# A change to a kernel

A Trainium2 kernel in raw Bass. Each change is traced through the code before it is run; then its result is given, and at the end why.

## The inputs

The reference program's inputs, by name, type and shape:

~~~text
x: float32 [8, 1024, 128]
adj: int32 [8, 1024, 1024]
L0_gnn_W: float32 [128, 128]
L0_gnn_a: float32 [256, 1]
L0_ffn_gamma: float32 [128]
L0_ffn_beta: float32 [128]
L0_ffn_Wr: float32 [128, 8]
L0_ffn_br: float32 [8]
L0_ffn_W1: float32 [8, 128, 256]
L0_ffn_b1: float32 [8, 256]
L0_ffn_W2: float32 [8, 256, 128]
L0_ffn_b2: float32 [8, 128]
L1_gnn_a0: float32 [128]
L1_gnn_a1: float32 [128]
L1_gnn_a2: float32 [128]
L1_gnn_a3: float32 [128]
L1_ffn_Wr: float32 [128, 8]
L1_ffn_br: float32 [8]
L1_ffn_W1: float32 [8, 128, 128]
L1_ffn_b1: float32 [8, 128]
L1_ffn_g1: float32 [8, 128]
L1_ffn_be1: float32 [8, 128]
L1_ffn_m1: float32 [8, 128]
L1_ffn_v1: float32 [8, 128]
L1_ffn_W2: float32 [8, 128, 128]
L1_ffn_b2: float32 [8, 128]
L1_ffn_g2: float32 [8, 128]
L1_ffn_be2: float32 [8, 128]
L1_ffn_m2: float32 [8, 128]
L1_ffn_v2: float32 [8, 128]
L1_ffn_Wo: float32 [8, 128, 128]
L1_ffn_bo: float32 [8, 128]
~~~

## The kernel

This version passes the check below. Parts that the changes do not touch are left out, as marked.

~~~python
from contextlib import ExitStack
from itertools import accumulate
import concourse.bass as bass
from concourse import mybir
F32 = mybir.dt.float32
BF16 = mybir.dt.bfloat16
I32 = mybir.dt.int32
ALU = mybir.AluOpType
ACT = mybir.ActivationFunctionType
AX_X = mybir.AxisListType.X
P = 128
HALF = 512
# ... lines 13 to 27 left out
    def end(self, turns):
        assert self.n == self.per, (self.n, self.per)
        self.base, self.n = self.start + turns * self.per, 0
def wait(eng, sem, value):
    if not isinstance(value, int) or value > 0:
        eng.wait_ge(sem, value)
def reached(n, k):
    return not isinstance(n, int) or n >= k
def program(nc, x, adj, p, out):
    B, N, D = x.shape
    NT = N // P
    E = p["L0_ffn_W1"].shape[0]
    HID = p["L0_ffn_W1"].shape[2]
    HC = HID // P
    assert D == P and N == 2 * HALF and HID == 2 * P and E * HID == 2 * N and E * P == N and N == NT * P
    with ExitStack() as whole:
        sems = []
        def sem(name):
            sems.append(name)
            return whole.enter_context(nc.semaphore(name))
        def sb(name, shape, dt=F32, ctx=whole):
            return ctx.enter_context(nc.sbuf_tensor(name, shape, dt))
        X = sb("X", [P, B * N])
# ... lines 51 to 58 stand in the diff
        order = sb("order", [P, E])
        WIDE = P + 2 + E
        Wg = sb("Wg", [P, WIDE])
        gb = sb("gb", [P, 2])
        W1 = sb("W1", [P, E * HID])
        W2 = sb("W2", [P, E * HC * P])
        Wr0 = sb("Wr0", [P, E])
        br0 = sb("br0", [P, E])
        b20 = sb("b20", [P, E * P])
        V1 = sb("V1", [P, E * P])
        V2 = sb("V2", [P, E * P])
        Vo = sb("Vo", [P, E * P])
        Wr1 = sb("Wr1", [P, E])
        br1 = sb("br1", [P, E])
        bo1 = sb("bo1", [E, P])
        names = ([("L0_ffn_b1", E * HC), ("L0_ffn_gamma", 1), ("L0_ffn_beta", 1)]
                 + [(f"L1_gnn_a{k}", 1) for k in range(4)]
                 + [(f"L1_ffn_{n}", E) for n in ("b1", "g1", "be1", "m1", "v1", "b2", "g2", "be2", "m2", "v2")])
        at, R = {}, 0
        for n, rows in names:
            at[n] = R
            R += rows
        prow = sb("prow", [R, P])
# ... lines 82 to 102 left out
            src = p[n]
            if n == "L0_ffn_b1":
                src = src.rearrange("e (c h) -> (e c) h", h=P)
            elif k == 1:
                src = src.rearrange("(o h) -> o h", o=1)
            loads.append((prow[at[n]:at[n] + k, :], src))
        with ExitStack() as ctx:
            A12 = sb("A12", [P, 2 * P], ctx=ctx)
            products = sb("products", [P, P], ctx=ctx)
            gat_loaded, cstep = sem("gat_loaded"), sem("const_step")
            block = ctx.enter_context(nc.Block())
            @block.sync
            def _(sp):
                sp.dma_start(X[:, 0:N].rearrange("p (t d) -> p t d", t=NT),
                             x[0].rearrange("(t p) d -> p t d", p=P)).then_inc(x_first, 16)
                sp.dma_start(Wg[:, 0:P], p["L0_gnn_W"]).then_inc(gat_loaded, 16)
                sp.dma_start(A12[:, :], p["L0_gnn_a"].rearrange("k o -> o k").to_broadcast([P, 2 * P])
                             ).then_inc(gat_loaded, 16)
                sp.dma_start(Wr0[:, :], p["L0_ffn_Wr"]).then_inc(gat_loaded, 16)
                sp.dma_start(br0[:, :], p["L0_ffn_br"].rearrange("(o e) -> o e", o=1).to_broadcast([P, E])
                             ).then_inc(gat_loaded, 16)
                for k, n in enumerate(("gamma", "beta")):
                    sp.dma_start(gb[:, k:k + 1], p[f"L0_ffn_{n}"].rearrange("(h o) -> h o", o=1)).then_inc(gat_loaded, 16)
# ... lines 126 to 132 stand in the diff
                    c.next()
                pool.wait_ge(cstep, c.now())
                for tile, fill in ((ident, 1.0), (identb, 1.0), (blockI, BLOCKED)):
# ... lines 136 to 142 stand in the diff
                    pool.wait_ge(cstep, c.next())
            @block.vector
            def _(dve):
                dve.wait_ge(gat_loaded, 96)
                nc.vector.tensor_scalar(Wg[:, P + 2:WIDE], Wr0[:, :], gb[:, 0:1], None, ALU.mult).then_inc(gat_loaded, 1)
                for k in range(2):
                    nc.vector.tensor_tensor_reduce(products[:, :], Wg[:, 0:P], A12[:, k * P:(k + 1) * P], 1.0, 0.0, ALU.mult,
                                                   ALU.add, Wg[:, P + k:P + k + 1]).then_inc(gat_loaded, 1)
                    dve.wait_ge(gat_loaded, 98 + k)
        def hold(eng, s, value):
            eng.wait_ge(s, value)
            eng.sem_inc(held, 1)
        def ln_stats(dve, b, ST, MV, stepsem, step, mv_ready):
            for t in range(NT):
                i = nc.vector.bn_stats(ST[:, t, :], X[:, bass.ds(b * N + t * P, P)])
            i.then_inc(stepsem, 1)
            hold(dve, stepsem, step.next())
            for t in range(NT):
                i = nc.vector.bn_aggr(MV[:, t, :], ST[:, t, :])
            i.then_inc(mv_ready, 1)
        def ln_root(pool, b, MV, RS, stepsem, step, mv_ready, rs_ready):
            pool.wait_ge(mv_ready, b + 1)
            nc.gpsimd.tensor_tensor(RS[:, 0, :], MV[:, :, 1], eps8, ALU.add).then_inc(stepsem, 1)
# ... lines 166 to 181 left out
        SEATS = B * N + BLOCK
        SPARE = E * SEATS
        sorted_x = nc.dram_tensor("sorted_x", [E * SEATS + BLOCK, P], F32).ap()
        sorted_y = nc.dram_tensor("sorted_y", [NB * BLOCK, P], F32).ap()
        assert P % E == 0 and P // E * BLOCK >= B * N
        zero = sb("zero", [P, BLOCK])
        sent, tail_rows = [sem(f"b_sent{q}") for q in range(2)], sem("b_tail_rows")
        SENT_LOW, SENT_ALL = (B // 2 - 1) * EACH, B // 2 * EACH
        XTN = sb("XTN", [P, B * N])
        FT = sb("FT", [P, N])
        early = sem("early")
        yb_stored = [sem(f"bb_yb_stored{q}") for q in range(2)]
        a0 = pcol[:, at["L1_gnn_a0"]:at["L1_gnn_a0"] + 1]
        mask0 = XTN[:, 0:2 * N].bitcast(BF16)
        x0t, x0ta = XTN[:, 2 * N:3 * N], XTN[:, 3 * N:4 * N]
        y0, y1 = (XTN[:, n * N:(n + 2) * N].rearrange("p (k d) -> p k d", d=P) for n in (6, 4))
        EARLY, RING = 12, 8
        TAKEN, TO_READY, UNTIL_READY = 5, 10, 11
        with ExitStack() as ctx:
            def tile(name, shape, dt=F32):
                return sb(name, shape, dt, ctx)
            ADJ = XTN[:, :].bitcast(I32).rearrange("p (t n) -> p t n", t=NT)
            HELD = NT * N // 2
# ... lines 205 to 211 stand in the diff
            XN, XNT = FT, tile("XNT", [P, N])
            H = tile("H", [P, 2, NT, WIDE])
# ... lines 214 to 220 stand in the diff
            EL, XR = Vo, [V1, V2]
            XG, STD = tile("XG", [P, 3, NT, E]), tile("STD", [P, NT])
            LG, Q, OH1, OH2, L2, SEAT = (tile(n, [P, NT, E]) for n in ("LG", "Q", "OH1", "OH2", "L2", "SEAT"))
            m1, m2, k1, dd, ex, s1 = (tile(n, [P, NT]) for n in ("m1", "m2", "k1", "dd", "ex", "s1"))
# ... lines 225 to 231 stand in the diff
            pf, ef, used, got, rel = (tile(n, [P, 1]) for n in ("pf", "ef", "used", "got", "rel"))
            ubf, below = tile("ubf", [P, 1], BF16), tile("below", [P, E], BF16)
            taken, rest = tile("taken", [P, 1]), tile("rest", [P, 1])
            within, upto_k = tile("within", [P, 2]), tile("upto_k", [1, 2])
            stored_by, until, UNTIL = tile("stored_by", [1, 2, NB + 1]), tile("until", [1, 2, 2]), tile("UNTIL", [1, 4], I32)
            pick8, full = tile("pick8", [P, E]), tile("full", [P, 1])
            jrow, dest = tile("jrow", [P, 1]), tile("dest", [P, 1])
            tail, koff, kspare = tile("tail", [1, E], I32), tile("koff", [1, NB]), tile("kspare", [1, NB])
            var, half, diff, prod = (tile(n, [P, 2 * E]) for n in ("bn_var", "bn_half", "bn_diff", "bn_prod"))
            lcol, lone = tile("lcol", [P, 1]), tile("lone", [1, 1])
            T = [ctx.enter_context(nc.psum_tensor(f"T{i}", [P, N], F32)) for i in range(2)]
            O = ctx.enter_context(nc.psum_tensor("O", [P, N], F32))
            M = [ctx.enter_context(nc.psum_tensor(f"M{i}", [P, HALF], F32)) for i in range(2)]
            F1T = M[1][:, :].bitcast(BF16)
            mv_ready, xn_ready, dstep, pstep, kept, looked, spread_ready, xr_ready = (sem("a_" + n) for n in (
                "mv_ready", "xn_ready", "dve_step", "pool_step", "kept", "looked", "spread_ready", "xr_ready"))
            xnt_ps, xnt_ready, elt_ps, x_added = ([sem(f"a_{n}{h}") for h in range(2)] for n in (
                "xnt_ps", "xnt_ready", "elt_ps", "x_added"))
            h_ps, h_ready = ([sem(f"a_{n}{k}") for k in range(3)] for n in ("h_ps", "h_ready"))
            root_ready, g_ps, g_ready, f2_ready, f1t_ps, f1r_ready, nm_ready, t_ready, r4_ready, y_ready, pr_ready = (
                sem("a_" + n) for n in ("root_ready", "g_ps", "g_ready", "f2_ready", "f1t_ps", "f1r_ready", "nm_ready", "t_ready", "r4_ready",
                                        "y_ready", "pr_ready"))
            hs_ready, pv_done, ex_ready, el_ready = (sem("a_" + n) for n in ("hs_ready", "pv_done", "ex_ready", "el_ready"))
# ... lines 255 to 273 left out
            bN, bU, bY = ([t[:, h * HALF:(h + 1) * HALF] for h in range(2)] for t in (T[0], T[1], O))
# ... lines 275 to 383 left out
            def _(pool):
                g_ = nc.gpsimd
                steps, consts = Count(), Count()
                def op(f, *a, **k):
                    f(*a, **k).then_inc(cstep, 1)
                    pool.wait_ge(cstep, consts.next())
                def norm(b):
                    pool.wait_ge(mv_ready, b + 1)
                    g_.tensor_tensor(ROOT[:, b % 2, :], SPREAD[:, b % 2, :], half8, ALU.pow).then_inc(pstep, 1)
# ... lines 393 to 395 left out
                    for t in range(NT):
                        i = g_.tensor_scalar(XN[:, t * P:(t + 1) * P], rows(b, t), LESS[:, b % 2, t:t + 1], ROOT[:, b % 2, t:t + 1],
                                            ALU.add, ALU.mult)
                    i.then_inc(xn_ready, 1)
                def root_r(b):
                    pool.wait_ge(spread_ready, b + 1)
                    g_.tensor_tensor(ROOT_R[:, b % 2, :], SPREAD_R[:, b % 2, :], half8, ALU.pow).then_inc(root_ready, 1)
                def norm_r(b):
                    pool.wait_ge(root_ready, b + 1)
                    if b >= 2:
                        pool.wait_ge(sent[b % 2], b // 2 * EACH)
                    for t in range(NT):
                        i = g_.tensor_scalar(XR[b % 2][:, t * P:(t + 1) * P], rows(b, t), LESS_R[:, b % 2, t:t + 1],
                                            ROOT_R[:, b % 2, t:t + 1], ALU.add, ALU.mult)
                    i.then_inc(xr_ready, 1)
                def send(b, kts):
                    for kt in kts:
                        if kt == 0:
                            pool.wait_ge(xr_ready, b + 1)
                            pool.wait_ge(at_ready, b + 1)
                        t = kt % NT
                        g_.indirect_dma_start(sorted_x, bass.IndirectOffsetOnAxis(ap=AT_I[b % 2][:, kt:kt + 1], axis=0),
                                             XR[b % 2][:, t * P:(t + 1) * P], None).then_inc(sent[b % 2], 16)
                g_.memset(XNT[:, 0:P], 1.0 / P).then_inc(g_ready, 1)
                norm(0)
# ... lines 421 to 427 stand in the diff
                op(g_.iota, ik[:, :], [[1, NB]], base=0, channel_multiplier=0)
                g_.tensor_copy(pf[:, :], ip[:, :]).then_inc(masks, 1)
                g_.tensor_copy(kth[:, :], ik[:, :]).then_inc(masks, 1)
                for g in range(G):
                    b, c = g // NT, g % NT
                    sending = b - 2 - (c == 0)
                    if sending == LAST - 2:
                        pool.wait_ge(t_ready, g + 1)
                        if c <= NT // 2:
                            send(sending, range(4 * c - 4, 4 * c))
                    elif sending >= 0:
                        pool.wait_ge(t_ready, g + 1)
                        k = (c - 1) % NT
                        send(sending, (2 * k, 2 * k + 1))
                    if c == 1 and b + 2 < B:
                        norm(b + 2)
                    if c == 5 and b >= 1:
                        root_r(b - 1)
                        norm_r(b - 1)
                    if c == 7 and b == 1:
                        pool.wait_ge(half_ready, 1)
                        pool.wait_ge(var_ready, 2)
                        g_.tensor_tensor(var[:, :], var[:, :], half[:, :], ALU.pow).then_inc(half_ready, 1)
                def send_pair(b, k):
                    send(b, (2 * k, 2 * k + 1))
                def gather(b, t):
                    for k in range(2):
                        col = b * 2 * NT + k * NT + t
                        g_.indirect_dma_start((y0, y1)[b][:, k * NT + t, :], None, sorted_y,
# ... lines 457 to 474 left out
                g_.tensor_tensor(RS0[:, 0, :], MV0[:, :, 1], eps8, ALU.add).then_inc(x0_done, 1)
                pool.wait_ge(x0_done, X0_MEANS + 1)
                g_.tensor_tensor(RS0[:, 1, :], RS0[:, 0, :], half8, ALU.pow).then_inc(x0_done, 1)
# ... lines 478 to 486 left out
            def _(pe):
                def turn_x(b, h):
# ... lines 489 to 494 left out
                    elif b >= 1:
                        pe.wait_ge(f1r_ready, b)
                        if b == 3:
                            pe.wait_ge(pcol_step, 2)
                    for t in range(4 * h, 4 * h + 4):
                        i = pe.transpose(M[h][:, t % 4 * P:(t % 4 + 1) * P], XN[:, t * P:(t + 1) * P], ident[:, :])
# ... lines 501 to 512 left out
                def turn_f1(b):
# ... lines 514 to 516 left out
                    for t in range(NT):
                        i = pe.transpose(F1T[0:3, t * P:(t + 1) * P], F3[:, t, :], identb[:, :])
                    i.then_inc(f1t_ps, 1)
                def turn_el(b, h):
# ... lines 521 to 529 left out
                    for t in range(4 * h, 4 * h + 4):
                        i = pe.transpose(M[h][:, t % 4 * P:(t % 4 + 1) * P], EL[:, t * P:(t + 1) * P], ident[:, :])
# ... lines 532 to 534 left out
                    for t in tiles:
                        i = pe.matmul(M[0][:, t * E:(t + 1) * E], EL[:, t * P:(t + 1) * P], Wg[:, P + 2:WIDE], start=True, stop=True)
                    if tiles[-1] == NT - 1:
                        i.then_inc(lg_ps, 1)
                def rank(b):
                    pe.wait_ge(ch_ready, b + 1)
                    RK = M[0]
                    pe.matmul(RK[:, 0:(NT + 1) * E], before[:, :], CH[:, :, :], start=True, stop=False)
                    for t in range(NT):
                        later = NT - t
                        i = pe.matmul(RK[:, (t + 1) * E:(NT + 1) * E].rearrange("p (l e) -> p l e", e=E), ones[:, :],
                                      CH[:, t:t + 1, :].to_broadcast([P, later, E]), start=False, stop=(t == NT - 1))
                    i.then_inc(rk_ps, 1)
                def logits(g):
                    b, c = g // NT, g % NT
                    if c == 0:
                        pe.wait_ge(f1r_ready, b + 1)
                    if g >= 2:
                        pe.wait_ge(y_ready, g - 1)
                    t = T[g % 2]
                    for h in range(2):
                        for r in range(4 * h, 4 * h + 4):
                            if c == 0:
# ... lines 558 to 564 stand in the diff
                    b, c = g // NT, g % NT
                    pe.wait_ge(hs_ready, g + 1)
                    for h in halves:
# ... lines 568 to 574 stand in the diff
                pe.matmul(M[0][:, 0:E], XNT[:, 0:P], Wg[:, P + 2:WIDE], start=True, stop=True)
                pe.matmul(M[0][:, E:2 * E], XNT[:, P:2 * P], Wr0[:, :], start=True, stop=True).then_inc(g_ps, 1)
                pe.wait_ge(g_ready, 3)
                for h in range(2):
                    turn_x(0, h)
                for k in range(3):
                    project(0, k)
                turn_f1(0)
                for g in range(G):
                    b, c = g // NT, g % NT
                    logits(g)
                    if c == 1 and b < LAST:
                        for h in range(2):
                            turn_x(b + 1, h)
                    if c == 2 and b < LAST:
                        for k in range(2):
                            project(b + 1, k)
                    if c == 3 and b < LAST:
                        project(b + 1, 2)
                    if c == 4 and b >= 1:
                        for h in range(2):
                            turn_el(b - 1, h)
                    if c == 5 and b >= 1:
# ... lines 598 to 600 left out
                    if c == 7 and b == 1:
                        pe.wait_ge(f1r_ready, 3)
                        pe.wait_ge(par_loaded, 16 * len(loads))
                        pe.transpose(M[1][:, 0:R], prow[:, :], ident[0:R, 0:R]).then_inc(pcol_step, 1)
# ... lines 605 to 609 left out
                    if b == LAST and c == 1:
                        pe.wait_ge(table_step, 1)
                        pe.matmul(M[1][:, 0:1], before[:, :], ubf[:, :], start=True, stop=True).then_inc(table_step, 1)
# ... lines 613 to 620 left out
                def turn(k):
# ... lines 622 to 624 left out
                    for t in range(4):
                        j = pe.transpose(bN[k % 2][:, t * P:(t + 1) * P], XB[:, k % 3, t, :], ident[:, :])
# ... lines 627 to 651 left out
                def turn_x0(h):
                    pe.wait_ge(x0_done, X0_NORM)
                    pe.wait_ge(table_step, TO_READY)
                    for t in range(4 * h, 4 * h + 4):
                        j = pe.transpose(XP[h][:, t % 4 * P:(t % 4 + 1) * P], FT[:, t * P:(t + 1) * P], ident[:, :])
                    j.then_inc(x0_done, 1)
                def turn_largest():
                    pe.wait_ge(x_added[1], B)
                    pe.wait_ge(largest_step, 1)
                    pe.transpose(PL[0:1, 0:P], lcol[:, :], ident[:, :]).then_inc(largest_step, 1)
                def rank_blocks():
                    pe.wait_ge(table_step, TAKEN + 1)
                    pe.matmul(TB[:, 0:1], before[:, :], ubf[:, :], start=True, stop=True)
                    pe.matmul(TB[:, 1:1 + E], ones[:, :], below[:, :], start=True, stop=True).then_inc(table_step, 1)
# ... lines 666 to 700 left out
            def _(act):
# ... lines 702 to 736 left out
                def grown(b):
                    if b >= 1:
                        act.wait_ge(lg_ps, b)
                    for h in range(2):
                        act.wait_ge(pv_done, 2 * (b + 1) * NT - 1 + h)
                        nc.scalar.activation(EL[:, h * HALF:(h + 1) * HALF], O[:, h * HALF:(h + 1) * HALF], ACT.Exp,
# ... lines 743 to 835 left out
            def _(dve):
                step = Count()
                v = nc.vector
                def op(f, *a, **k):
                    f(*a, **k).then_inc(dstep, 1)
                    dve.wait_ge(dstep, step.next())
# ... lines 842 to 866 left out
                        dve.wait_ge(x_added[h], b + 1)
                    moments(b)
                    if b >= 2:
                        dve.wait_ge(xr_ready, b - 1)
                    v.tensor_scalar(LESS_R[:, b % 2, :], MV[:, :, 0], -1.0, None, ALU.mult)
                    v.tensor_scalar(SPREAD_R[:, b % 2, :], MV[:, :, 1], 1.0 + EPS, EPS * EPS, ALU.mult, ALU.add
                                    ).then_inc(spread_ready, 1)
                def parts(b):
                    for k in range(3):
                        dve.wait_ge(h_ready[k], b + 1)
                    if b >= 1:
                        dve.wait_ge(f1t_ps, b)
                    q = b % 2
                    op(v.tensor_copy, F3[:, :, 0], H[:, q, :, P])
                    op(v.tensor_tensor, FR[:, :], H[:, q, :, P], F3[:, :, 0], ALU.subtract)
                    op(v.tensor_copy, F3[:, :, 1], FR[:, :])
                    v.tensor_tensor(F3[:, :, 2], FR[:, :], F3[:, :, 1], ALU.subtract)
                    if b >= 2:
                        dve.wait_ge(r4_ready, (b - 1) * NT)
                    v.tensor_scalar(F2[:, q, :], H[:, q, :, P + 1], 4.0, None, ALU.mult).then_inc(f2_ready, 1)
                    op(v.tensor_tensor, STD[:, :], SPREAD[:, q, :], ROOT[:, q, :], ALU.mult)
                    v.tensor_tensor(XG[:, b % 3, :, :], H[:, q, :, P + 2:WIDE], wide(STD[:, :]), ALU.mult)
                def copy_f1(b):
# ... lines 890 to 896 stand in the diff
                        dve.wait_ge(pv_done, 2 * (g - 3))
                    v.tensor_tensor_reduce(Y[:, g % 4, :], T[g % 2][:, :], R4[:, g % 2, :], -SLOPE, 3.0e38, ALU.add,
                                           ALU.min, NMX[:, g % 4:g % 4 + 1]).then_inc(y_ready, 1)
                def share(g):
                    b, c = g // NT, g % NT
                    dve.wait_ge(pr_ready, g + 1)
                    op(v.reciprocal, RZ[:, g % 4:g % 4 + 1], Z[:, g % 4:g % 4 + 1])
                    if g >= 3:
                        dve.wait_ge(pv_done, 2 * (g - 2))
                    v.tensor_scalar(HS[:, g % 3, :], H[:, b % 2, c, 0:P], RZ[:, g % 4:g % 4 + 1], None, ALU.mult
                                    ).then_inc(hs_ready, 1)
                def elu(b):
                    for h in range(2):
                        dve.wait_ge(ex_ready, 2 * b + h + 1)
                        el = EL[:, h * HALF:(h + 1) * HALF]
                        v.scalar_tensor_tensor(out=el, in0=el, scalar=1.0, in1=O[:, h * HALF:(h + 1) * HALF], op0=ALU.min,
                                               op1=ALU.max).then_inc(el_ready, 1)
                def add(b):
                    for h in range(2):
                        dve.wait_ge(elt_ps[h], b + 1)
                        xb = X[:, b * N + h * HALF:b * N + (h + 1) * HALF]
                        v.scalar_tensor_tensor(out=xb, in0=M[h][:, :], scalar=-1.0, in1=xb, op0=ALU.add,
                                               op1=ALU.add).then_inc(x_added[h], 1)
# ... lines 920 to 963 left out
                def block_rows():
                    dve.wait_ge(masks, 2)
                    op(v.tensor_reduce, mine[:, :], ident[:, :].rearrange("p (j e) -> p e j", e=E), AX_X, ALU.add)
# ... lines 967 to 1027 left out
                        op(v.tensor_scalar, stored_by[:, b, 0:NB], kth[0:1, :], upto_k[:, b:b + 1], 16.0, ALU.is_lt, ALU.mult)
                    op(v.tensor_reduce, until[:, :, :], stored_by[:, :, :].rearrange("p b (k q) -> p b q k", q=2), AX_X, ALU.add)
                    v.tensor_copy(UNTIL[:, :], until[:, :, :].rearrange("p b q -> p (b q)")).then_inc(table_step, 1)
                def largest():
                    dve.wait_ge(largest_step, 2)
                    op(v.tensor_reduce, lone[:, :], PL[0:1, 0:P], AX_X, ALU.max)
                    v.tensor_scalar(flag[:, :], lone[:, :], 0.0, None, ALU.is_gt)
                def col(n):
                    return pcol[:, at[f"L1_ffn_{n}"]:at[f"L1_ffn_{n}"] + E]
                def variances():
                    dve.wait_ge(pcol_step, 1)
                    v.tensor_copy(pcol[:, :], M[1][:, 0:R]).then_inc(pcol_step, 1)
                    dve.wait_ge(pcol_step, 2)
                    for k in range(2):
                        v.tensor_scalar(var[:, k * E:(k + 1) * E], col(f"v{k + 1}"), BN_EPS, None, ALU.add).then_inc(var_ready, 1)
                def batch_norms():
                    dve.wait_ge(half_ready, 2)
                    for k in range(2):
                        u, w = diff[:, k * E:(k + 1) * E], prod[:, k * E:(k + 1) * E]
                        s, t = bn[:, 2 * k * E:(2 * k + 1) * E], bn[:, (2 * k + 1) * E:(2 * k + 2) * E]
                        op(v.tensor_tensor, u, col(f"b{k + 1}"), col(f"m{k + 1}"), ALU.subtract)
                        op(v.tensor_tensor, s, col(f"g{k + 1}"), var[:, k * E:(k + 1) * E], ALU.mult)
                        op(v.tensor_tensor, w, u, s, ALU.mult)
# ... lines 1051 to 1057 stand in the diff
                v.memset(stored_by[:, :, :], 0.0)
                dve.wait_ge(x_first, 16)
                stats(0)
                dve.wait_ge(g_ps, 1)
                v.tensor_tensor(Wg[:, P + 2:WIDE], Wg[:, P + 2:WIDE], M[0][:, 0:E], ALU.subtract)
                v.tensor_tensor(br0[:, :], br0[:, :], M[0][:, E:2 * E], ALU.add).then_inc(g_ready, 1)
                for t in range(NT):
                    convert(0, t)
                dve.wait_ge(x_second, 16)
                stats(1)
                parts(0)
                copy_f1(0)
                for g in range(G):
                    b, c = g // NT, g % NT
                    if c == 3 and b >= 1:
                        elu(b - 1)
                    shift(g)
                    if g >= 1:
                        share(g - 1)
                    if c == 0 and b >= 2:
                        seat(b - 2)
                        if b == LAST:
                            full_blocks()
# ... lines 1081 to 1230 left out
        def edge_attention(kinds, ctx, pre):
            def tile(name, shape, dt=F32):
                return sb(pre + name, shape, dt, ctx)
# ... lines 1234 to 1248 left out
            O = ctx.enter_context(nc.psum_tensor(pre + "O", [P, HALF], F32))
            M = ctx.enter_context(nc.psum_tensor(pre + "M", [P, HALF], F32))
# ... lines 1251 to 1317 left out
            def _(pe):
                def turn_x(b, h, second=False):
# ... lines 1320 to 1324 left out
                    for t in range(4):
                        i = pe.transpose(M[:, t * P:(t + 1) * P], XN[:, bass.ts(4 * h + t, P)], ident[:, :])
                    i.then_inc(xt_ps, 1)
                def turn_next(b, h, turned):
# ... lines 1329 to 1333 left out
                    for t in range(4):
                        i = pe.transpose(M[:, t * P:(t + 1) * P], XNN[:, bass.ts(4 * h + t, P)], ident[:, :])
                    i.then_inc(nt_ps, 1)
                def scores(b, r):
                    g = b * NT + r
                    hold(pe, made, g + 1)
                    for k in range(K):
# ... lines 1341 to 1343 left out
                        for h in range(2):
                            pe.matmul(t[:, h * HALF:(h + 1) * HALF], AK[:, r % 2, k, :],
                                      XT[:, bass.ds((b % 2) * N + h * HALF, HALF)], start=True, stop=False)
                            i = pe.matmul(t[:, h * HALF:(h + 1) * HALF], blockI[:, :], NK[:, r % 2, k, h * HALF:(h + 1) * HALF],
                                          start=False, stop=True)
                        i.then_inc(t_ready, 1)
                def turn_p(b, r):
                    pe.wait_ge(pr_ready, b * NT + r + 1)
                    for h in range(2):
                        wait(pe, tp_read[h], b * NT + r)
                        for c in range(4):
                            i = pe.transpose(TP[h][:, c * P:(c + 1) * P], PR[:, r % 2, (4 * h + c) * P:(4 * h + c + 1) * P],
                                             ident[:, :])
                        i.then_inc(tp_ps[h], 1)
                def attend(b, r):
# ... lines 1359 to 1361 left out
                    for h in range(2):
                        hold(pe, tp_read[h], b * NT + r + 1)
                        for c in range(4 * h, 4 * h + 4):
                            i = pe.matmul(O[:, 0:P], PT[:, r % 2, c * P:(c + 1) * P], XB[:, bass.ds((b % 2) * N + c * P, P)],
# ... lines 1366 to 1448 left out
            def _(dve):
# ... lines 1450 to 1486 left out
                def add(b, r):
# ... lines 1488 to 1492 left out
                    nc.vector.scalar_tensor_tensor(out=xb, in0=O[:, 0:P], scalar=RZ[:, r % 2:r % 2 + 1], in1=xb,
# ... lines 1494 to 1551 left out
        def one_kind(ctx):
            def tile(name, shape, dt=F32):
                return sb("f_" + name, shape, dt, ctx)
# ... lines 1555 to 1565 left out
            O = ctx.enter_context(nc.psum_tensor("f_O", [P, HALF], F32))
            M = ctx.enter_context(nc.psum_tensor("f_M", [P, HALF], F32))
# ... lines 1568 to 1656 left out
            def _(pe):
                def turn(use):
# ... lines 1659 to 1662 left out
                    for t in range(4 * h, 4 * h + 4):
                        src = XNN[:, t * P:(t + 1) * P] if kind == "n" else xn(b)[:, t * P:(t + 1) * P]
                        i = pe.transpose(M[:, t % 4 * P:(t % 4 + 1) * P], src, ident[:, :])
                    i.then_inc(m_ps, 1)
                def scores(g):
# ... lines 1668 to 1672 left out
                    for h in range(2):
# ... lines 1674 to 1679 left out
                        i = pe.matmul(T[g % 2][:, h * HALF:(h + 1) * HALF], identb[:, :], mask(g)[:, h * HALF:(h + 1) * HALF],
                                      start=False, stop=True)
                    i.then_inc(t_ready, 1)
                def turn_p(g):
                    pe.wait_ge(pr_ready, g + 1)
                    for h in range(2):
                        if g >= 1:
                            pe.wait_ge(pt_ready[h], g)
                        for c in range(4 * h, 4 * h + 4):
                            i = pe.transpose(TP[h][:, c % 4 * P:(c % 4 + 1) * P], Y[:, g % 3, c * P:(c + 1) * P], ident[:, :])
                        i.then_inc(tp_ps[h], 1)
                def attend(g):
# ... lines 1692 to 1694 left out
                    for h in range(2):
                        pe.wait_ge(pt_ready[h], g + 1)
                        for c in range(4 * h, 4 * h + 4):
                            i = pe.matmul(O[:, 0:P], PT[:, g % 2, c * P:(c + 1) * P], xn(b)[:, c * P:(c + 1) * P],
# ... lines 1699 to 1758 left out
            def _(dve):
# ... lines 1760 to 1770 left out
                def add(g):
# ... lines 1772 to 1776 left out
                    v.scalar_tensor_tensor(out=xb, in0=O[:, 0:P], scalar=RZ[:, g % RING:g % RING + 1], in1=xb, op0=ALU.mult,
# ... lines 1778 to 1852 left out
                    if g >= 2:
                        add(g - 2)
                    if 3 <= g < LAST * NT + 3:
                        stats_next(g - 3)
                    if 4 <= g < LAST * NT + 4:
                        mean_next(g - 4)
                    prepare(g // NT, g % NT)
                    if g >= NT and g % NT == 5:
                        norm_next(g // NT - 1)
                add(G - 2)
                add(G - 1)
        several = nc.values_load(flag[:, :], min_val=0, max_val=1)
        with nc.If(several > 0):
            with ExitStack() as ctx:
                edge_attention(4, ctx, "g_")
        with nc.Else():
            with ExitStack() as ctx:
                one_kind(ctx)
        with ExitStack() as ctx:
            def tile(name, shape, dt=F32):
                return sb(name, shape, dt, ctx)
            S, G, LAST = 2 * E, 2 * E * B, B - 1
            AGO = 20
# ... lines 1876 to 1882 stand in the diff
            XNN = b20
            U1, U2, Y, M = ([ctx.enter_context(nc.psum_tensor(f"e{n}{i}", [P, HALF], F32)) for i in range(2)]
                            for n in ("U1", "U2", "Y", "M"))
            W3T = Y[1][:, :].bitcast(BF16)
            (dstep, mv_ready, rs_ready, xn_ready, m_ps, m_read, lg_ps, lg_ready, ex_ready, w_ready, w3t_ps, wt3_ready, bc_ps,
             bc_read) = (sem("d_" + n) for n in (
                 "dve_step", "mv_ready", "rs_ready", "xn_ready", "m_ps", "m_read", "lg_ps", "lg_ready", "ex_ready", "w_ready",
                 "w3t_ps", "wt3_ready", "bc_ps", "bc_read"))
            u1_ready, h1_ready, u2_ready, h2_ready, gw_ready, y_mm, bias_added = (sem("e_" + n) for n in (
                "u1_ready", "h1_ready", "u2_ready", "h2_ready", "gw_ready", "y_mm", "bias_added"))
            x_added, stored = ([sem(f"e_{n}{h}") for h in range(2)] for n in ("x_added", "stored"))
            def h2(j):
                k = j % AGO
                if k < AGO - 8:
                    return H2[:, k, :]
                k -= AGO - 8
                return (W1, W2)[k // 4][:, k % 4 * HALF:(k % 4 + 1) * HALF]
            def x_half(j):
                b, q = j // S, j // E % 2
                return X[:, b * N + q * HALF:b * N + (q + 1) * HALF]
            block = ctx.enter_context(nc.Block())
            @block.sync
            def _(sp):
# ... lines 1906 to 1919 left out
            def _(pe):
# ... lines 1921 to 1942 left out
                def turn_x(h):
                    pe.wait_ge(xn_ready, h + 1)
                    for t in range(4 * h, 4 * h + 4):
                        i = pe.transpose(M[h][:, t % 4 * P:(t % 4 + 1) * P], XNN[:, t * P:(t + 1) * P], ident[:, :])
# ... lines 1947 to 1957 left out
                def turn_w():
                    pe.wait_ge(w_ready, 1)
                    for t in range(NT):
                        i = pe.transpose(W3T[0:3 * E, t * P:(t + 1) * P], W3[:, t, :], identb[:, :])
                    i.then_inc(w3t_ps, 1)
                    for h in range(2):
                        for t in range(4):
                            i = pe.transpose(M[h][0:E, t * P:(t + 1) * P], W8[:, 4 * h + t, :], ident[:, :])
                        i.then_inc(m_ps, 1)
                def spread(k):
                    if k == 0:
                        pe.wait_ge(wt3_ready, 1)
# ... lines 1970 to 1972 left out
                    pe.matmul(Y[k % 2][:, :], pick[:, e * P:(e + 1) * P], WT3[:, q * HALF:(q + 1) * HALF], start=True, stop=True
                              ).then_inc(bc_ps, 1)
                def bias():
                    for h in range(2):
                        pe.wait_ge(m_read, 3 + h)
                        for t in range(4):
                            i = pe.matmul(M[h][:, t * P:(t + 1) * P], WT8[:, (4 * h + t) * P:(4 * h + t + 1) * P], bo1[:, :],
# ... lines 1980 to 2028 left out
            def _(dve):
                step = Count()
                v = nc.vector
                def op(f, *a, **k):
                    f(*a, **k).then_inc(dstep, 1)
                    dve.wait_ge(dstep, step.next())
# ... lines 2035 to 2046 left out
                        i = v.tensor_scalar(XNN[:, t * P:(t + 1) * P], X[:, LAST * N + t * P:LAST * N + (t + 1) * P],
                                            MV[:, t, 0:1], RS[:, 1, t:t + 1], ALU.subtract, ALU.mult)
                        if t % 4 == 3:
                            i.then_inc(xn_ready, 1)
                    for h in range(2):
                        dve.wait_ge(m_ps, h + 1)
                        v.tensor_copy(XTN[:, LAST * N + h * HALF:LAST * N + (h + 1) * HALF], M[h][:, :]).then_inc(m_read, 1)
                def shares():
                    dve.wait_ge(lg_ps, 1)
                    op(v.scalar_tensor_tensor, out=LG[:, :, :], in0=Y[0][:, 0:NT * E].rearrange("p (t e) -> p t e", e=E),
                       scalar=1.0 / B, in1=br1[:, :].unsqueeze(1).to_broadcast([P, NT, E]), op0=ALU.mult, op1=ALU.add)
                    op(v.tensor_reduce, mx[:, :], LG[:, :, :], AX_X, ALU.max)
                    v.tensor_tensor(LG[:, :, :], LG[:, :, :], wide(mx), ALU.subtract).then_inc(lg_ready, 1)
                    dve.wait_ge(ex_ready, 1)
                    op(v.tensor_reduce, sm[:, :], EX[:, :, :], AX_X, ALU.add)
                    op(v.reciprocal, rs[:, :], sm[:, :])
                    op(v.tensor_tensor, W8[:, :, :], EX[:, :, :], wide(rs), ALU.mult)
                    op(v.tensor_copy, W3[:, :, 0:E], W8[:, :, :])
                    op(v.tensor_tensor, WR[:, :, :], W8[:, :, :], W3[:, :, 0:E], ALU.subtract)
                    op(v.tensor_copy, W3[:, :, E:2 * E], WR[:, :, :])
                    v.tensor_tensor(W3[:, :, 2 * E:3 * E], WR[:, :, :], W3[:, :, E:2 * E], ALU.subtract).then_inc(w_ready, 1)
                def copy_spread(k):
                    dve.wait_ge(bc_ps, k + 1)
                    q, e = k // E, k % E
# ... lines 2071 to 2077 stand in the diff
                    for k in range(6):
                        copy_spread(k)
                    for h in range(2):
                        dve.wait_ge(m_ps, 5 + h)
                        v.tensor_copy(BIAS[:, h * HALF:(h + 1) * HALF], M[h][:, :]).then_inc(m_read, 1)
                    for k in range(6, S):
                        copy_spread(k)
                def weight(j):
                    q, e = j // E % 2, j % E
                    if j == 0:
                        dve.wait_ge(bc_read, S)
                    dve.wait_ge(h2_ready, j + 1)
                    if j >= 2:
                        dve.wait_ge(y_mm, j - 1)
                    v.tensor_tensor(GW[:, j % 2, :], h2(j), WBC[:, e, q * HALF:(q + 1) * HALF], ALU.mult).then_inc(gw_ready, 1)
                def add_bias(j):
                    if j == 0:
                        dve.wait_ge(m_read, 6)
                    v.tensor_tensor(x_half(j), x_half(j), BIAS[:, j // E % 2 * HALF:(j // E % 2 + 1) * HALF], ALU.add
                                    ).then_inc(bias_added, 1)
                def add(j):
# ... lines 2099 to 2104 stand in the diff
                for j in range(G + 4):
                    if j < G:
                        weight(j)
                    if j < G and j % E == 5:
                        add_bias(j - 5)
                    if j >= 11 and j % E == 3:
                        add(j - 11)
_PARAMS = (["L0_gnn_W", "L0_gnn_a"] + [f"L0_ffn_{n}" for n in ("gamma", "beta", "Wr", "br", "W1", "b1", "W2", "b2")]
           + [f"L1_gnn_a{k}" for k in range(4)]
           + [f"L1_ffn_{n}" for n in ("Wr", "br", "W1", "b1", "g1", "be1", "m1", "v1", "W2", "b2", "g2", "be2", "m2", "v2",
                                      "Wo", "bo")])
def kernel(**inputs):
    import numpy as np
    import concourse.bacc as bacc
    from concourse.bass_utils import run_bass_kernel_spmd
    nc = bacc.Bacc("TRN2", target_bir_lowering=False, num_devices=1)
    arrays, given = {}, {}
    for name in ["x", "adj"] + _PARAMS:
        a = np.ascontiguousarray(inputs[name])
        arrays[f"in_{name}"] = a
        given[name] = nc.dram_tensor(f"in_{name}", a.shape, mybir.dt.from_np(a.dtype), kind="ExternalInput").ap()
    x, adj = given.pop("x"), given.pop("adj")
    out = nc.dram_tensor("out_x", x.shape, F32, kind="ExternalOutput").ap()
    program(nc, x, adj, given, out)
    return run_bass_kernel_spmd(nc, [arrays], core_ids=[0]).results[0]["out_x"]
~~~

## The check

Each version is built for the chip and then run in the instruction-level simulator with its race detector on. The run must end, and the outputs must be finite and agree with the reference within bounds. A version can fail by a data race, a semaphore race, a deadlock, NaN or inf, wrong values, a read of memory that it has not written, or a refusal by the build. The simulator fills memory that was never written with NaN and refuses most reads of bytes that still belong to an earlier tile.

## Change 1, to the kernel above

~~~diff
--- before.py
+++ after.py
@@ -51,8 +51,8 @@
         ident = sb("ident", [P, P])
         identb = sb("identb", [P, P], BF16)
         blockI = sb("blockI", [P, P], BF16)
-        ones3 = sb("ones3", [3, P], BF16)
-        pick = sb("pick", [3 * E, E * P], BF16)
+        ones = sb("ones", [P, P], BF16)
+        pick = sb("pick", [P, E * P], BF16)
         minus_half = sb("minus_half", [P, B * NT])
         eps_all = sb("eps_all", [P, B * NT])
         half8, eps8 = minus_half[:, 0:NT], eps_all[:, 0:NT]
@@ -126,7 +126,7 @@
             @block.gpsimd
             def _(pool):
                 c = Count()
-                for tile, value in ((ident, 0.0), (identb, 0.0), (blockI, 0.0), (pick, 0.0), (ones3, 1.0),
+                for tile, value in ((ident, 0.0), (identb, 0.0), (blockI, 0.0), (pick, 0.0), (ones, 1.0),
                                     (minus_half, -0.5), (eps_all, EPS), (minus1, -1.0),
                                     *((order[:, e:e + 1], float(E - e)) for e in range(E))):
                     nc.gpsimd.memset(tile[:, :], value).then_inc(cstep, 1)
@@ -136,7 +136,7 @@
                     nc.gpsimd.affine_select(out=tile[:, :], in_=tile[:, :], compare_op=ALU.not_equal, fill=fill,
                                             base=0, pattern=[[-1, P]], channel_multiplier=1).then_inc(cstep, 1)
                     c.next()
-                v = pick[:, :].rearrange("r (e m) -> r e m", e=E)
+                v = pick[0:3 * E, :].rearrange("r (e m) -> r e m", e=E)
                 for k in range(3):
                     nc.gpsimd.affine_select(out=v, in_=v, compare_op=ALU.not_equal, fill=1.0, base=-k * E,
                                             pattern=[[-1, E], [0, P]], channel_multiplier=1).then_inc(cstep, 1)
@@ -205,7 +205,7 @@
             NMW = tile("NMW", [P, 2 * HELD])
             NM = NMW[:, :].bitcast(BF16).rearrange("p (q t n) -> p q t n", q=2, t=NT)
             seen = tile("seen", [P, 2, N], BF16)
-            one_row = tile("one_row", [1, HALF], BF16)
+            one_row = tile("one_row", [P, HALF], BF16)
             ST, MV = tile("ST", [P, NT, 6]), tile("MV", [P, NT, 2])
             LESS, SPREAD, ROOT, LESS_R, SPREAD_R, ROOT_R = (tile(n, [P, 2, NT]) for n in (
                 "LESS", "SPREAD", "ROOT", "LESS_R", "SPREAD_R", "ROOT_R"))
@@ -214,7 +214,7 @@
             F2 = tile("F2", [P, 2, NT])
             F3 = tile("F3", [P, NT, 3], BF16)
             FR = tile("FR", [P, NT])
-            F1R = tile("F1R", [3, 2, N], BF16)
+            F1R = tile("F1R", [P, 2, N], BF16)
             R4, Y = tile("R4", [P, 2, N]), tile("Y", [P, 4, N])
             NMX, Z, RZ = (tile(n, [P, 4]) for n in ("NMX", "Z", "RZ"))
             HS = tile("HS", [P, 3, P])
@@ -225,7 +225,7 @@
             CH = tile("CH", [P, NT + 1, E], BF16)
             NEXT = tile("NEXT", [P, E])
             AT = tile("AT", [P, 2, NT])
-            before, ones = tile("before", [P, P], BF16), tile("ones", [P, P], BF16)
+            before = tile("before", [P, P], BF16)
             mine, upto = tile("mine", [P, E]), tile("upto", [P, E])
             ip, ik = tile("ip", [P, 1], I32), tile("ik", [P, NB], I32)
             rowno, kth, hot = tile("rowno", [P, 1]), tile("kth", [P, NB]), tile("hot", [P, NB])
@@ -421,7 +421,6 @@
                 norm(1)
                 g_.memset(zero[:, :], 0.0).then_inc(zero_ready, 1)
                 g_.memset(half[:, :], -0.5).then_inc(half_ready, 1)
-                op(g_.memset, ones[:, :], 1.0)
                 g_.affine_select(out=before[:, :], in_=ones[:, :], compare_op=ALU.is_gt, fill=0.0, base=0,
                                 pattern=[[1, P]], channel_multiplier=-1).then_inc(before_ready, 1)
                 op(g_.iota, ip[:, :], [[0, 1]], base=0, channel_multiplier=1)
@@ -558,7 +557,7 @@
                                 pe.wait_ge(nm_ready, b * NT + r + 1)
                             pe.matmul(t[:, r * P:(r + 1) * P], NM[:, b % 2, r, c * P:(c + 1) * P],
                                       identb[:, :], start=(r % 4 == 0), stop=False)
-                        i = pe.matmul(t[:, h * HALF:(h + 1) * HALF], ones3[:, :], F1R[:, b % 2, h * HALF:(h + 1) * HALF],
+                        i = pe.matmul(t[:, h * HALF:(h + 1) * HALF], ones[:, :], F1R[:, b % 2, h * HALF:(h + 1) * HALF],
                                       start=False, stop=True)
                     i.then_inc(t_ready, 1)
                 def attend(g, halves=(0, 1)):
@@ -568,7 +567,7 @@
                         if c == 0:
                             if b >= 1:
                                 pe.wait_ge(el_ready, 2 * b - 1 + h)
-                            pe.matmul(O[:, h * HALF:(h + 1) * HALF], ones3[0:1, :], one_row[:, :], start=True, stop=False)
+                            pe.matmul(O[:, h * HALF:(h + 1) * HALF], ones[:, :], one_row[:, :], start=True, stop=False)
                         pe.matmul(O[:, h * HALF:(h + 1) * HALF], HS[:, g % 3, :], Y[:, g % 4, h * HALF:(h + 1) * HALF],
                                   start=False, stop=(c == NT - 1)).then_inc(pv_done, 1)
                 pe.wait_ge(g_ready, 2)
@@ -890,7 +889,7 @@
                     dve.wait_ge(f1t_ps, b + 1)
                     if b >= 2:
                         dve.wait_ge(t_ready, (b - 1) * NT)
-                    v.tensor_copy(F1R[:, b % 2, :], F1T[0:3, 0:N]).then_inc(f1r_ready, 1)
+                    v.tensor_copy(F1R[0:3, b % 2, :], F1T[0:3, 0:N]).then_inc(f1r_ready, 1)
                 def shift(g):
                     dve.wait_ge(r4_ready, g + 1)
                     if g >= 4:
@@ -1051,7 +1050,8 @@
                         v.tensor_tensor(t, w, col(f"be{k + 1}"), ALU.add)
                 dve.wait_ge(g_ready, 1)
                 v.tensor_scalar(XNT[:, P:2 * P], XNT[:, 0:P], gb[:, 1:2], float(P), ALU.mult, ALU.mult).then_inc(g_ready, 1)
-                v.memset(one_row[:, :], 1.0)
+                op(v.memset, F1R[:, :, :], 0.0)
+                v.memset(one_row[:, :], 1.0 / P)
                 for e in range(E):
                     v.memset(NEXT[:, e:e + 1], float(e * SEATS))
                 v.memset(CH[:, :, :], 0.0)
@@ -1876,7 +1876,7 @@
             BIAS, WBC = tile("BIAS", [P, N]), tile("WBC", [P, E, N])
             LG, EX, W8, WR = (tile("d" + n, [P, NT, E]) for n in ("LG", "EX", "W8", "WR"))
             mx, sm, rs = (tile("d" + n, [P, NT]) for n in ("mx", "sm", "rs"))
-            W3, WT3, WT8 = tile("dW3", [P, NT, 3 * E], BF16), tile("dWT3", [3 * E, N], BF16), tile("dWT8", [E, N])
+            W3, WT3, WT8 = tile("dW3", [P, NT, 3 * E], BF16), tile("dWT3", [P, N], BF16), tile("dWT8", [E, N])
             ST, MV, RS = tile("dST", [P, NT, 6]), tile("dMV", [P, NT, 2]), tile("dRS", [P, 2, NT])
             H1, GW = (tile(n, [P, 2, HALF]) for n in ("H1", "dGW"))
             H2 = tile("H2", [P, AGO - 8, HALF])
@@ -2071,7 +2071,7 @@
                     v.tensor_copy(WBC[:, e, q * HALF:(q + 1) * HALF], Y[k % 2][:, :]).then_inc(bc_read, 1)
                 def copy_shares():
                     dve.wait_ge(w3t_ps, 1)
-                    v.tensor_copy(WT3[:, :], W3T[0:3 * E, 0:N]).then_inc(wt3_ready, 1)
+                    v.tensor_copy(WT3[0:3 * E, :], W3T[0:3 * E, 0:N]).then_inc(wt3_ready, 1)
                     for h in range(2):
                         dve.wait_ge(m_ps, 3 + h)
                         v.tensor_copy(WT8[:, h * HALF:(h + 1) * HALF], M[h][0:E, :]).then_inc(m_read, 1)
@@ -2099,6 +2099,7 @@
                     dve.wait_ge(bias_added, j // E + 1)
                     dve.wait_ge(y_mm, j + E)
                     v.tensor_tensor(x_half(j), Y[j // E % 2][:, :], x_half(j), ALU.add).then_inc(x_added[j // E % 2], 1)
+                op(v.memset, WT3[:, :], 0.0)
                 last_norm()
                 shares()
                 copy_shares()
~~~

### Trace

1. The hunks in order.
 - `ones3` [3,P] becomes `ones` [P,P] at `whole` scope; `pick` goes from 3E to P partitions.
 - The Pool constant loop fills `ones` instead of `ones3`.
 - The selects act on `pick[0:3 * E, :]`.
 - `one_row` goes from 1 to P partitions.
 - `F1R` goes from 3 to P partitions.
 - The inner `ones` tile is dropped, `before` stays.
 - `op(g_.memset, ones...)` on Pool (`cstep`) is removed.
 - The logits matmul reads `ones[:, :]` against `F1R` on all partitions, in PSUM `T`.
 - The attend opener reads `ones` against `one_row`, in PSUM `O`.
 - `copy_f1` writes `F1R[0:3, ...]`.
 - DVE gains a memset of `F1R` through `op` (`dstep`), and `one_row` gets 1/P.
 - `WT3` goes to P partitions, `copy_shares` writes rows 0:3E, and DVE gains a memset of `WT3`.

2. Sizes. From `HID == 2 * P` and `E * HID == 2 * N` with N = 1024, E = 8 and 3E = 24. Bytes per partition: `ones3` cost 128*2 = 256, and the new outer `ones` costs 256. `pick` costs 1024*2 = 2048 before and after; `one_row` 1024, `F1R` 4096 and `WT3` 2048 are likewise unchanged, since fewer partitions still reserve the bytes on all. The attention scope loses the inner 256. No scope grows.

3. First block, Pool. Is `ones` complete before its first reader? The loop memsets each listed tile with `.then_inc(cstep, 1)` and `c.next()`; the list has the same length, as one entry replaced another. Then `pool.wait_ge(cstep, c.now())` holds Pool until every memset is done, `ones` included. The count values are unaltered. The readers sit in a later Block, after this wait in Pool's own stream and after the block ends.

4. `pick`. The memset covers `pick[:, :]`, now 128 partitions of 1024 elements, value 0. The selects cover partitions 0..23 with `rearrange("r (e m) -> r e m")`: k = 0 fills where r = e, k = 1 where r = 8+e, k = 2 where r = 16+e. Each is followed by `pool.wait_ge(cstep, c.next())`, and the first follows the `c.now()` wait. Widening the view to 128 rows would still leave rows above 23 unequal for every e in 0..7; the slice simply avoids touching them. Rows 24..127 stay 0. They carry no stale data into the weights.

5. The removed Pool op. It incremented `cstep` and waited `consts.next()`, first value 1. The helper `op` calls `consts.next()` at each use, so the following `iota` for `ip` takes 1 instead of 2, and the increments are one fewer as well. Did the removed wait protect anything else? The neighbours are `memset zero` (own semaphore `zero_ready`), `memset half` (`half_ready`, and Pool waits `half_ready` 1 at c == 7 before using it) and `affine_select` into `before`, whose only input is `ones`, closed by step 3. `ip` is still completed by its own `op` before `tensor_copy(pf, ip)`. The Trainium skill's GPSIMD reference warns that consecutive Pool instructions do not order the Q7 cores against each other; here no Pool instruction now reads something an unwaited one wrote. An absolute wait on `cstep` by another engine would be in left-out lines; none is printed.

6. `rank` on PE reads `ones[:, :]` and `before`. `before` keeps `before_ready`. `ones` is now written earlier than before, with the same value 1.0 and the same shape. `rank_blocks` reads `ones` against `below` with 128 rows each: same operands as before.

7. `F1R` rows 3..127. Who writes them before PE reads? DVE: `op(v.memset, F1R[:, :, :], 0.0)` increments `dstep` and waits `step.next()`, so it is complete before DVE continues. Later `copy_f1(0)` writes rows 0:3 of slot 0 and increments `f1r_ready`. `logits(0)` waits `f1r_ready >= 1`. For b = 1, slot 1: both slots were zeroed, copy rows 0:3, `f1r_ready` 2. For b = 2, slot 0 is rewritten only after `t_ready >= NT` = 8, meaning all eight logits of batch 0. Rows above 2 are never rewritten. At b = LAST the slot is b % 2, same pattern. The memset and copy overlap in rows 0:3 on DVE, with the `dstep` wait between.

8. Value of the logits term: sum over k = 0..2 of 1*F1R[k] plus 125 products 1*0. The same sum as with three rows. Operand legality: stationary [128 rows, 128 cols] bf16, moving [128 rows, 512 cols] bf16, output 512 fp32, one bank. Both start at partition 0. `start=False` into columns that the identity matmuls of the same bank already wrote with their `start` at r % 4 == 0.

9. `one_row`. Value 1.0 / 128 = 2^-7, exact in bf16. The product with `ones` summed over 128 rows is 128 * 2^-7 = 1 exactly in fp32, which is what the single-row 1*1 gave. The matmul has `start=True`, so it clears its bank and opens the O group, c == 0 only; the c = 1..7 HS matmuls add. Its memset has no increment of its own. PE reads it in `attend(0)` after `hs_ready >= 1`, which DVE raises from `share(0)`, far behind the memset in the DVE stream and after many `op` waits (for example in `parts(0)`). `one_row` is never rewritten afterwards, so no later hazard arises.

10. The first DVE neighbourhood: `XNT[:, P:2*P]` write with `g_ready`, then `op(memset F1R)`. Can the `dstep` wait hang? `step.next()` advances once per `op`, and the memset raises the semaphore without depending on PE. PE meanwhile can pass `g_ready >= 2` and run its two matmuls; DVE later waits `g_ps` 1. No cycle.

11. `WT3` in the last block. `op(v.memset, WT3[:, :], 0.0)` precedes `last_norm()` and waits on `dstep` with the local Count at its first value. `copy_shares` waits `w3t_ps` 1 and writes rows 0:24, then `wt3_ready`; PE's `spread(0)` waits `wt3_ready` 1. So rows 24..127 are zero and complete. The matmul reads `pick[:, e*P:(e+1)*P]` (128x128) and `WT3[:, q*HALF:...]` (128x512): row counts match. For k = 0, e = 0: rows 0, 8, 16 sum the three bf16 parts; for k = 15, e = 7: rows 7, 15, 23. Correct as before.

12. Does the early `WT3` memset touch bytes another party still uses? The tile is separate within its ExitStack, and the preceding scope's Block has ended. Whether a transfer from the earlier scope could outlive it is in left-out lines; nothing printed leaves one into that scope's tiles.

13. Stale names: `ones3` no longer appears in printed lines, and `pick` has its one printed consumer in `spread`. Duplicate name "ones" would need the inner tile, which is gone.

14. Weighing: every widened operand has its extra partitions written and ordered before PE reads, sums are exact, no scope grows and counters are self-adjusting. The riskiest new access is PE's read of `F1R` rows 3..127, closed by `op(v.memset, F1R[:, :, :], 0.0)` ahead of `f1r_ready`. The forecast is a pass, with small doubt for unseen users of the altered names.

Verdict before the run: it passes the check (chance of passing: 91 in 100).

### Result

The version passed the check. It also gave the right result on a Trainium2 chip.

## Why change 1 passed

A near version failed with a data race:

~~~text
RaceCondition: Single-core race (core 0)
WRITE(one_row) without proper synchronization with prior op WRITE(one_row) which is DVE instruction #8, but this WRITE is only synchronized with DVE instructions through #5.
Prior Instruction I-6574 : DVE Memset out=[dt.uint32@one_row_set:[[256, 128], [1, 256]]] mode=Const constant=0 
Current Instruction I-6575 : DVE Memset out=[dt.bfloat16@one_row_set:[[512, 1], [1, 512]]] mode=Const constant=16256 
~~~

From that version to this one:

~~~diff
--- before.py
+++ after.py
@@ -1051,7 +1051,6 @@
                 dve.wait_ge(g_ready, 1)
                 v.tensor_scalar(XNT[:, P:2 * P], XNT[:, 0:P], gb[:, 1:2], float(P), ALU.mult, ALU.mult).then_inc(g_ready, 1)
-                v.memset(F1R[:, :, :], 0.0)
-                v.memset(one_row[:, :], 0.0)
-                v.memset(one_row[0:1, :], 1.0)
+                op(v.memset, F1R[:, :, :], 0.0)
+                v.memset(one_row[:, :], 1.0 / P)
                 for e in range(E):
                     v.memset(NEXT[:, e:e + 1], float(e * SEATS))
@@ -2101,5 +2100,5 @@
                     dve.wait_ge(y_mm, j + E)
                     v.tensor_tensor(x_half(j), Y[j // E % 2][:, :], x_half(j), ALU.add).then_inc(x_added[j // E % 2], 1)
-                v.memset(WT3[:, :], 0.0)
+                op(v.memset, WT3[:, :], 0.0)
                 last_norm()
                 shares()
~~~

The widening makes PE contract over 128 rows, so every added row needs a finite, correct value, and writes to overlapping bytes must be ordered. The easiest place to break was `one_row`. The near version wrote it twice: `v.memset(one_row[:, :], 0.0)`, then `v.memset(one_row[0:1, :], 1.0)`, with no wait between. The message names that pair: I-6574 writes 256 uint32 on 128 partitions with 0, and I-6575 writes 512 bf16 on one partition with 16256, the bit pattern of 1.0. The second was synchronized only through DVE #5, while the first is #8. Being on one engine did not count as order; that rule comes from the message.

This version has one write, `v.memset(one_row[:, :], 1.0 / P)`, so there is no overlapping pair. Against `ones[:, :]` it gives 128 * 2^-7 = 1 exactly.

`F1R` and `WT3` do get two overlapping DVE writes. `op(v.memset, F1R[:, :, :], 0.0)` and `op(v.memset, WT3[:, :], 0.0)` raise `dstep` and wait for it before `F1R[0:3, b % 2, :]` and `WT3[0:3 * E, :]` are copied. Whether those two bare memsets would also have been reported is not run: the message stops at `one_row`, and waits of later `op` calls lie between memset and copy.

The trace in hindsight. The forecast was right. Steps 7, 9 and 11 decided it: `F1R` and `WT3` are zeroed under a `dstep` wait, and `one_row` has a single writer and an exact value. Step 9 has one false count: "the c = 1..7 HS matmuls add". The `HS` matmul stands outside `if c == 0`, so c = 0 to 7 all add, eight per half. Step 5's `cstep` values and step 12 rested on left-out lines; so did step 6 on where PE waits for `before_ready`. The pass settles those doubts for the paths that this run executed, and the chip gave the right result. The trace did not weigh two unwaited writes of `one_row`, which this version does not have.

To carry over. When a matmul operand is widened to all 128 partitions, check that the added rows are filled before PE reads them, and that a fill and a later write to a subset of the same rows on DVE have a wait or an explicit drain between them, or, for a constant such as `one_row` against `ones`, use one uniform fill such as 1/P.
